# A change to a kernel

A Trainium2 kernel in Tile for eight cores. Each change is traced through the code before it is run; then its result is given, and at the end why.

## The inputs

From the reference program:

~~~python
kernel_name = 'mk_conv_attn_hybrid_d2_conv_nhwc768_r4_7e7bc7'
~~~

The reference program's inputs, by name, type and shape, before any split over the cores:

~~~text
x: bfloat16 [8, 32, 32, 192]
L0_conv_qkv_w: bfloat16 [192, 576]
L0_conv_qkv_b: bfloat16 [576]
L0_conv_proj_w: bfloat16 [192, 192]
L0_conv_proj_b: bfloat16 [192]
L0_conv_rel_pos_h: bfloat16 [63, 16]
L0_conv_rel_pos_w: bfloat16 [63, 16]
L1_attn_Wq: bfloat16 [192, 192]
L1_attn_bq: bfloat16 [192]
L1_attn_Wk: bfloat16 [192, 192]
L1_attn_bk: bfloat16 [192]
L1_attn_Wv: bfloat16 [192, 192]
L1_attn_bv: bfloat16 [192]
L1_ffn_W1: bfloat16 [16, 192, 192]
L1_ffn_b1: bfloat16 [16, 192]
L1_ffn_W2: bfloat16 [16, 192, 192]
L1_ffn_b2: bfloat16 [16, 192]
L1_ffn_Wg: bfloat16 [16, 192]
L1_ffn_bg: bfloat16 [16]
~~~

## The kernel

This version passes the check below. Parts that the changes do not touch are left out, as marked.

~~~python
import ml_dtypes
import numpy as np
from contextlib import ExitStack
import concourse.bass as bass
from concourse import mybir
from concourse.kernels.custom_comms.mesh import tile_mesh_allgather_device
BF = mybir.dt.bfloat16
F32 = mybir.dt.float32
U32 = mybir.dt.uint32
ACTF = mybir.ActivationFunctionType
OP = mybir.AluOpType
def input_shard_spec():
    return {"x": (("core_a", "core_b", "hbm"), None, None, None)}
def consts_np():
# ... lines 15 to 17 left out
    for kt in range(8):
        for q in range(128):
            m = (q % 4) * 4 + kt % 4
            for j in range(4):
                oha[32 * j + 16 + m, kt, q] = 1.0
    c["oha"] = oha.reshape(128, 1024)
    ohb = np.zeros((128, 128))
    for q in range(128):
# ... lines 26 to 36 stand in the diff
            for hf in range(2):
                for m in range(16):
                    qw, kw = 8 * cc + tt, 4 * hf + m % 4 + 8 * (m // 4)
                    ea[qw - kw + 31, tt, cc, hf, m] = 1.0
    c["ea"] = ea.reshape(63, 1024)
    eb = np.zeros((63, 32, 32))
    for qh in range(32):
# ... lines 44 to 58 stand in the diff
    cnp, gmat = consts_np()
    x = ins["x"]
    out = outs[0]
    with ExitStack() as es:
# ... lines 63 to 72 stand in the diff
        def m32(name="m"):
            return mp.tile([128, 512], F32, tag="m", name=name)
        def m16(name="mb"):
            return mp.tile([128, 1024], BF, tag="m", name=name)
        xsb = sb("xsb", [128, 8, 192])
        xv = x[0].rearrange("h w c -> (h w) c").rearrange("(p t) c -> p t c", p=128)
        def const(name, shape):
            arr = cnp[name].astype(ml_dtypes.bfloat16)
            d = nc.inline_tensor(arr, name="c_" + name)
            t = cp.tile(shape, BF, name="k_" + name)
            return d, t
        ident_d, ident = const("ident", [128, 128])
        SY.dma_start(out=ident[:], in_=ident_d[:])
        SY.dma_start(out=xsb[:, 0:4, :], in_=xv[:, 0:4, :])
        S.dma_start(out=xsb[:, 4:8, :], in_=xv[:, 4:8, :])
# ... lines 88 to 91 left out
        S.dma_start(out=relw[:, :, 0:16], in_=ins["L0_conv_rel_pos_w"][:, :].unsqueeze(1).to_broadcast([63, 4, 16]))
        S.dma_start(out=relh[:, :, 0:16], in_=ins["L0_conv_rel_pos_h"][:, :].unsqueeze(1).to_broadcast([63, 4, 16]))
# ... lines 94 to 97 left out
        w1A = sb("w1A", [128, 576])
        w1B = sb("w1B", [65, 576])
        SY.dma_start(out=w1A[:], in_=ins["L0_conv_qkv_w"][0:128, :])
        SY.dma_start(out=w1B[0:64, :], in_=ins["L0_conv_qkv_w"][128:192, :])
        SY.dma_start(out=w1B[64:65, :], in_=ins["L0_conv_qkv_b"][:].unsqueeze(0))
        gm_d = nc.inline_tensor(gmat.astype(np.float32), name="c_gm")
        gmA = cp.tile([128, 192], F32, name="gmA")
# ... lines 105 to 112 stand in the diff
        SY.dma_start(out=ohb[:], in_=ohb_d[:])
        eps5 = cp.tile([128, 1], F32, name="eps5")
        V.memset(eps5[:], 1e-5)
        wtmp = cp.tile([128, 1], F32, name="wtmp")
        S.preload_act_table_set("natural_log_exp_and_others")
        S.activation(wtmp[:], eps5[:], ACTF.Exp)
        ZZ = sb("ZZ", [128, 12288], tag="Z")
# ... lines 120 to 124 left out
            pa = sb(name + "pA", [128, 3, 4, 32])
            pb = sb(name + "pB", [65, 3, 4, 32])
# ... lines 127 to 132 left out
        xnA = sb("xnA", [128, 1024])
        xnB = sb("xnB", [65, 1024])
        G.memset(xnB[64:65, :], 1.0)
        mhalf = cp.tile([128, 8], F32, name="mhalf")
        G.memset(mhalf[:], -0.5)
        wq = pad_alloc("wq")
        wk_ = pad_alloc("wk")
# ... lines 140 to 147 stand in the diff
        Va2 = sb("Va2", [128, 8, 12, 32])
# ... lines 149 to 156 stand in the diff
            T.transpose(xTB[0:64, tt * 128:(tt + 1) * 128], xsb[:, tt, 128:192], ident[:])
        stA = wk.tile([128, 2, 6], F32, tag="gst", name="gstA")
        stB = wk.tile([128, 2, 6], F32, tag="gst", name="gstB")
        gs = wk.tile([128, 4], F32, tag="gs", name="gs")
        for h in range(2):
            V.bn_stats(stA[:, h, :], xTA[:, h * 512:h * 512 + 512])
        mvA = wk.tile([128, 2], F32, tag="gmv", name="mvA")
        V.bn_aggr(mvA[:], stA[:])
        junk = sb("junk", [64, 1024], tag="res")
        S.activation(junk[:], xTB[0:64, :], ACTF.Copy, accum_out=gs[0:64, 2:3])
        S.activation(junk[:], xTB[0:64, :], ACTF.Square, accum_out=gs[0:64, 3:4])
        V.tensor_copy(gs[:, 0:1], mvA[:, 0:1])
        V.scalar_tensor_tensor(gs[:, 1:2], mvA[:, 0:1], mvA[:, 0:1], mvA[:, 1:2], OP.mult, OP.add)
        V.tensor_scalar(gs[0:64, 2:4], gs[0:64, 2:4], 1.0 / 1024, None, OP.mult)
# ... lines 171 to 179 stand in the diff
            var = wk.tile([128, 1], F32, tag="ngv", name="ngv" + nm)
            V.scalar_tensor_tensor(var[0:n, :], g[0:n, 0:1], g[0:n, 0:1], g[0:n, 1:2], OP.mult, OP.subtract)
            lv = wk.tile([128, 1], F32, tag="ngl", name="ngl" + nm)
            S.activation(lv[0:n, :], var[0:n, :], ACTF.Ln, scale=-1.0, bias=eps5[0:n, :])
            rs = wk.tile([128, 1], F32, tag="ngr", name="ngr" + nm)
            S.activation(rs[0:n, :], lv[0:n, :], ACTF.Exp, scale=-0.5)
            nb = wk.tile([128, 1], F32, tag="ngb", name="ngb" + nm)
# ... lines 187 to 200 stand in the diff
                T.matmul(mz[:, h * 512:h * 512 + 512], lhsT=relw[:].rearrange("p a b -> p (a b)"), rhs=ea[:, h * 512:h * 512 + 512], start=True, stop=True)
            za = ZA.rearrange("p a b c d e -> p (a b c) d e")
            for j in range(4):
                r = slice(32 * j, 32 * j + 32)
                S.copy(ZB[r, :, j, :], mh[r, 0:1024].rearrange("p (a m) -> p a m", m=32))
            for h in range(2):
                for j in range(4):
                    r = slice(32 * j, 32 * j + 32)
                    eng = S.copy if (h == 0 and j % 2 == 0) else V.tensor_copy
                    eng(za[r, h * 32:h * 32 + 32, j, 16:32], mz[r, h * 512:h * 512 + 512].rearrange("p (a m) -> p a m", m=16))
# ... lines 211 to 217 stand in the diff
            T.matmul(dst_ps, lhsT=w[1][:, g].rearrange("p j c -> p (j c)"), rhs=sB_[:, c], start=False, stop=True)
        def k1(g, blk):
            ps = m32("k1ps")
            proj_T(ps[:], wk_, g, xnA, xnB, blk)
            c = slice(blk * 512, blk * 512 + 512)
            V.tensor_tensor(Ka[:, g, c], ps[:], oha[:, c], OP.add)
        def q1_parts(g, blk, first=False):
            st = {}
            c = slice(blk * 512, blk * 512 + 512)
            ev = S.copy if first else V.tensor_copy
            def p0():
                ps = m32("q1ps")
                proj_T(ps[:], wq, g, xnA, xnB, blk)
                st["q"] = wk.tile([128, 512], BF, tag="qT", name="qT")
                ev(st["q"][:], ps[:])
# ... lines 233 to 246 stand in the diff
                for qh in range(32):
                    rq = qT[:].rearrange("p (t q) -> p t q", t=4)[:, :, 4 * qh:4 * qh + 4]
                    ro = rb[:].rearrange("p (t q) -> p t q", t=4)[:, :, 4 * qh:4 * qh + 4]
                    T.matmul(ro, lhsT=ZB[:, qh].rearrange("p j m -> p (j m)"), rhs=rq, start=True, stop=True)
                ev(RW[:, g, c], rb[:])
            return [p0, pb, lambda: pa(0), lambda: pa(1)]
        def vproj(dst, sA_, sB_, wvA, wvB, t0):
            ps = m32("vps")
            for u in range(2):
                c = slice((t0 + u) * 128, (t0 + u) * 128 + 128)
                o = ps[:, u * 192:u * 192 + 192]
                T.matmul(o, lhsT=sA_[:, c], rhs=wvA, start=True, stop=False)
                T.matmul(o, lhsT=sB_[:, c], rhs=wvB, start=False, stop=True)
            V.tensor_copy(dst[:, t0:t0 + 2, :, 0:16], ps[:, 0:384].rearrange("p (t h c) -> p t h c", t=2, h=12))
        U_all = {}
        class Stream:
# ... lines 263 to 270 stand in the diff
                    w = self.size
                    self.cur = scp.tile([128, w * 512], F32, tag="sc%d" % w, name="sct")
                    self.pt = pp.tile([128, w * 512], BF, tag="P%d" % w, name="P")
                    self.units = []
                b = len(self.units)
                self.units.append((u, self.cur[:, b * 512:b * 512 + 512], self.pt[:, b * 512:b * 512 + 512]))
                if len(self.units) == self.size:
                    self.flush()
            def flush(self):
# ... lines 280 to 314 stand in the diff
        bgd = Background()
        rcall = sb("rcall", [128, 192], F32)
        def norm_o(g, n, U, O, rc):
            nt = n // 128
            ub = wk.tile([128, 512], BF, tag="ub", name="ub")
            V.tensor_copy(ub[:, 0:n], U[:, 0:n])
            tp = m16("utp")
            for tl in range(nt):
                T.transpose(tp[:, tl * 128:(tl + 1) * 128], ub[:, tl * 128:(tl + 1) * 128], ident[:])
            tv = tp[:, 0:n].rearrange("p (t j c) -> p t j c", t=nt, j=4)
            r4 = rc.rearrange("p (t j o) -> p t j o", t=nt, j=4)
            V.reciprocal(r4, tv[:, :, :, 16:17])
            V.tensor_tensor(O[:, 0:nt, g * 64:(g + 1) * 64].rearrange("p t (j c) -> p t j c", j=4),
# ... lines 328 to 348 stand in the diff
            n = len(tts)
            mv = wk.tile([128, 4, 2], F32, tag="lmv", name="lmv")
            for i, tt in enumerate(tts):
                st = wk.tile([128, 6], F32, tag="lst", name="lst")
                V.bn_stats(st[:], t[:, tt, :])
                V.bn_aggr(mv[:, i, :], st[:])
            ve = wk.tile([128, 4], F32, tag="lve", name="lve")
            V.tensor_scalar(ve[:, 0:n], mv[:, 0:n, 1], 1e-5, None, OP.add)
            rs = wk.tile([128, 4], F32, tag="lrs", name="lrs")
            G.tensor_tensor(rs[:, 0:n], ve[:, 0:n], mhalf[:, 0:n], OP.pow)
            nb = wk.tile([128, 4], F32, tag="lnb", name="lnb")
            V.scalar_tensor_tensor(nb[:, 0:n], mv[:, 0:n, 0], -1.0, rs[:, 0:n], OP.mult, OP.mult)
            for i, tt in enumerate(tts):
                V.tensor_scalar(dst(i), t[:, tt, :], rs[:, i:i + 1], nb[:, i:i + 1], OP.mult, OP.add)
        def to_T(src, dA, dB, co):
            tp = m16("ttp")
# ... lines 365 to 371 left out
        W = {}
        tn = {}
        def post1_parts(blk, O):
            st = {}
            def proj(tp):
                ps = m32("pjp")
                for u in range(2):
                    tl = tp * 2 + u
                    c = slice(tl * 128, tl * 128 + 128)
                    o = ps[:, u * 192:u * 192 + 192]
                    T.matmul(o, lhsT=oTA[:, c], rhs=W["pw"][0][:], start=True, stop=False)
                    T.matmul(o, lhsT=oTB[:, c], rhs=W["pw"][1][:], start=False, stop=True)
                t0 = blk * 4 + tp * 2
                V.tensor_tensor(t1[:, t0:t0 + 2, :].rearrange("p a b -> p (a b)"), ps[:, 0:384],
                                xsb[:, t0:t0 + 2, :].rearrange("p a b -> p (a b)"), OP.add)
            def ln():
                st["tn"] = wk.tile([128, 4, 192], BF, tag="tn", name="tn")
                layernorm(t1, [blk * 4 + i for i in range(4)], lambda i: st["tn"][:, i, :])
            def alloc():
                if blk == 0:
                    tn["A"] = sb("tnA", [128, 1024], tag="xnA")
                    tn["B"] = sb("tnB", [65, 1024], tag="xnB")
                    G.memset(tn["B"][64:65, :], 1.0)
                to_T(lambda tl: st["tn"][:, tl, :], tn["A"], tn["B"], blk * 512)
            return [lambda: to_T(lambda tl: O[:, tl, :], oTA, oTB, 0), lambda: proj(0), lambda: proj(1), ln, alloc]
        Q2, K2 = {}, {}
        def qk2_parts(blk):
            def al():
                Q2[blk] = sb("Q2_%d" % blk, [128, 3, 512], tag="Q0%d" % blk)
                K2[blk] = sb("K2_%d" % blk, [128, 3, 512], tag="Q1%d" % blk)
            def one(g, which):
                if not (blk in Q2):
                    al()
                w, d = (W["k2"], K2) if which == "k" else (W["q2"], Q2)
                ps = m32("qk2")
                proj_T(ps[:], w, g, tn["A"], tn["B"], blk)
                V.tensor_copy(d[blk][:, g, :], ps[:])
            r = []
            for g in range(3):
                r.append(lambda g=g: one(g, "k"))
                r.append(lambda g=g: one(g, "q"))
                if g == 0:
                    for tp in range(2):
                        r.append(lambda tp=tp: vproj(Va2, tn["A"], tn["B"], W["v2"][0][:], W["v2"][1][:], blk * 4 + tp * 2))
            return r
        blocks1 = {0: (0, 512), 1: (512, 512)}
        def scores1(units):
            for pas in range(2):
                for (u, o, _) in units:
                    g, j, kts, blk = u
                    kt = kts[0]
# ... lines 423 to 427 left out
        O1 = {b: wk.tile([128, 4, 192], BF, tag="O", name="O1_%d" % b) for b in range(2)}
# ... lines 429 to 431 left out
        for f in q1_parts(0, 0, True):
            f()
        def wload(name, wap, bap):
            a = sb(name + "A", [128, 192])
            b = sb(name + "B", [65, 192])
            SY.dma_start(out=a[:], in_=wap[0:128, :])
            SY.dma_start(out=b[0:64, :], in_=wap[128:192, :])
# ... lines 439 to 448 stand in the diff
            W["q2s"] = wload("q2", ins["L1_attn_Wq"], ins["L1_attn_bq"])
            W["k2s"] = wload("k2", ins["L1_attn_Wk"], ins["L1_attn_bk"])
            W["v2"] = wload("v2", ins["L1_attn_Wv"], ins["L1_attn_bv"])
            W["wg"] = sb("wgs", [16, 192])
            SY.dma_start(out=W["wg"][:], in_=ins["L1_ffn_Wg"][:, :])
            W["1s"] = load_w("L1_ffn_W1")
            for n in ("b1", "b2"):
                W[n] = sb(n + "s", [16, 192])
                SY.dma_start(out=W[n][:], in_=ins["L1_ffn_" + n][:, :])
            W["bg"] = sb("bgs", [1, 16])
            SY.dma_start(out=W["bg"][:], in_=ins["L1_ffn_bg"][:].unsqueeze(0))
            io_d = nc.inline_tensor(np.tile(np.arange(16, dtype=np.float32), (128, 1)), name="c_iota")
            W["iota"] = cp.tile([128, 16], F32, name="iota16")
            SY.dma_start(out=W["iota"][:], in_=io_d[:])
            W["q2"] = pad_alloc("wq2")
            W["k2"] = pad_alloc("wk2")
            pad_fill(W["q2"], W["q2s"][0], W["q2s"][1], 0)
            pad_fill(W["k2"], W["k2s"][0], W["k2s"][1], 0)
# ... lines 467 to 483 stand in the diff
            ps = m16("wgp")
            T.transpose(ps[:, 0:16], W["wg"][:, 0:128], ident[0:16, 0:16])
            T.transpose(ps[:, 16:32], W["wg"][:, 64:192], ident[0:16, 0:16])
            V.tensor_copy(wgA[:], ps[:, 0:16])
# ... lines 488 to 506 stand in the diff
        bgd.flush()
# ... lines 508 to 514 stand in the diff
                    g, j, kts, blk = u
                    off, n = blocks2[blk]
                    if i >= len(kts):
                        continue
                    kt = kts[i]
                    r = slice(32 * j, 32 * j + 32)
                    k4 = (kt % 4) * 128
                    T.matmul(o[:, i * n:(i + 1) * n], lhsT=K2[kt // 4][r, g, k4:k4 + 128],
                             rhs=Q2[off // 512][r, g, off % 512:off % 512 + n], start=True, stop=True)
        O2 = {b: sb("O2_%d" % b, [128, n // 128, 192]) for b, (_, n) in blocks2.items()}
        s2 = Stream(scores2, float(1.0 / np.sqrt(192.0)), make_av(Va2, blocks2, O2, 96))
        s2.hook = bgd.tick
        res = sb("res", [128, 8, 192], tag="res")
# ... lines 528 to 641 stand in the diff
            tile_mesh_allgather_device(tc, every[:, :, c], res[:, t0:t1_, :].rearrange("p t c -> p (t c)"), "R p f -> S p R f",
                                       replica_groups=GROUP)
            SY.dma_start(out=ov[:, :, c], in_=every[:, :, c])
        def merge(*ls):
            r = []
            n = max(len(l) for l in ls)
# ... lines 648 to 650 left out
                        r.append(l[i])
            return r
        def banks(blk, g, kts):
            off, n = blocks2[blk]
            m = 512 // n
            for k0 in range(0, len(kts), m):
# ... lines 657 to 703 stand in the diff
~~~

## The check

Each version is built for the chip and then run in the instruction-level simulator with its race detector on. The run must end, and the outputs must be finite and agree with the reference within bounds. A version can fail by a data race, a semaphore race, a deadlock, NaN or inf, wrong values, a read of memory that it has not written, or a refusal by the build. The simulator fills memory that was never written with NaN and refuses most reads of bytes that still belong to an earlier tile. Tile gives a tile its slot at its first write; tiles of one tag take their slots in the order in which the code first writes them, while other ready work may be reordered; a deadlock over slots is found when the kernel is built.

## Change 1, to the kernel above

~~~diff
--- before.py
+++ after.py
@@ -26,11 +26,6 @@
         for j in range(4):
             ohb[32 * j + q // 4, q] = 1.0
     c["ohb"] = ohb
-    idq = np.zeros((128, 128))
-    for j in range(4):
-        for d in range(16):
-            idq[32 * j + d, 32 * j + d] = 0.25
-    c["idq"] = idq
     ea = np.zeros((63, 8, 4, 2, 16))
     for tt in range(8):
         for cc in range(4):
@@ -44,15 +39,15 @@
         for kh in range(32):
             eb[qh - kh + 31, qh, kh] = 1.0
     c["eb"] = eb.reshape(63, 1024)
-    sel = np.zeros((16, 24, 128))
-    for i in range(24):
-        for q in range(128):
-            sel[(i * 128 + q) // 192, i, q] = 1.0
-    c["sel"] = sel.reshape(16, 24 * 128)
+    sel = np.zeros((16, 16, 128))
+    for e in range(16):
+        sel[e, e, :] = 1.0
+    c["sel"] = sel.reshape(16, 16 * 128)
     ch = np.arange(192)
     gm = (ch[:, None] // 6 == ch[None, :] // 6) / 6.0
     return c, gm
 GROUP = [list(range(8))]
+PRIO = 120
 def kernel(tc, ins, outs):
     nc = tc.nc
     V, S, G, T, SY = nc.vector, nc.scalar, nc.gpsimd, nc.tensor, nc.sync
@@ -63,10 +58,10 @@
         cp = es.enter_context(tc.sbuf_pool(name="const", bufs=1))
         big = es.enter_context(tc.sbuf_pool(name="big", bufs=1))
         wk = es.enter_context(tc.sbuf_pool(name="work", bufs=2))
-        pp = es.enter_context(tc.sbuf_pool(name="pp", bufs=10))
+        pp = es.enter_context(tc.sbuf_pool(name="pp", bufs=5))
         scp = es.enter_context(tc.psum_pool(name="scp", bufs=1))
         up = es.enter_context(tc.psum_pool(name="up", bufs=1))
-        mp = es.enter_context(tc.psum_pool(name="mp", bufs=2))
+        mp = es.enter_context(tc.psum_pool(name="mp", bufs=1))
         dp = es.enter_context(tc.tile_pool(name="dp", bufs=1, space=bass.MemoryType.DRAM))
         def sb(name, shape, dt=BF, tag=None):
             return big.tile(shape, dt, name=name, tag=tag or name)
@@ -105,8 +100,6 @@
         gmB = cp.tile([64, 192], F32, name="gmB")
         SY.dma_start(out=gmA[:], in_=gm_d[0:128, :])
         SY.dma_start(out=gmB[:], in_=gm_d[128:192, :])
-        idq_d, idq = const("idq", [128, 128])
-        SY.dma_start(out=idq[:], in_=idq_d[:])
         oha_d, oha = const("oha", [128, 1024])
         SY.dma_start(out=oha[:], in_=oha_d[:])
         ohb_d, ohb = const("ohb", [128, 128])
@@ -140,8 +133,10 @@
         pad_fill(wk_, w1A, w1B, 192)
         pad_fill(wq, w1A, w1B, 0)
         G.memset(ZZ[:, 4096:8192].bitcast(U32), 0)
-        Va1 = sb("Va1", [128, 8, 12, 32])
-        G.memset(Va1[:], 1.0)
+        KV = sb("KV", [128, 6144], tag="X1")
+        Va1 = KV[:, 0:3072].rearrange("p (a b c) -> p a b c", a=8, b=12)
+        Ka = KV[:, 3072:6144].rearrange("p (a b) -> p a b", a=3)
+        G.memset(Va1, 1.0)
         oTA = sb("oTA", [128, 512])
         oTB = sb("oTB", [65, 512])
         G.memset(oTB[64:65, :], 1.0)
@@ -149,8 +144,9 @@
         G.memset(Va2[:], 1.0)
         ones1 = cp.tile([1, 128], BF, name="ones1")
         G.memset(ones1[:], 1.0)
-        xTA = m16("xTA")
-        xTB = m16("xTB")
+        px = scp.tile([128, 2048], F32, tag="sc4", name="px")
+        xTA = px[:, 0:512].bitcast(BF)
+        xTB = px[:, 512:1024].bitcast(BF)
         for tt in range(8):
             T.transpose(xTA[:, tt * 128:(tt + 1) * 128], xsb[:, tt, 0:128], ident[:])
         for tt in range(8):
@@ -171,9 +167,8 @@
         gps = up.tile([128, 512], F32, tag="u", name="gps")
         T.matmul(gps[:, 0:2], lhsT=gmA[:, 0:128], rhs=gs[:, 0:2], start=True, stop=False)
         T.matmul(gps[:, 0:2], lhsT=gmB[:, 0:128], rhs=gs[0:64, 2:4], start=False, stop=True)
-        gpb = scp.tile([128, 1024], F32, tag="sc2", name="gpb")
-        T.matmul(gpb[0:64, 0:2], lhsT=gmA[:, 128:192], rhs=gs[:, 0:2], start=True, stop=False)
-        T.matmul(gpb[0:64, 0:2], lhsT=gmB[:, 128:192], rhs=gs[0:64, 2:4], start=False, stop=True)
+        T.matmul(gps[0:64, 4:6], lhsT=gmA[:, 128:192], rhs=gs[:, 0:2], start=True, stop=False)
+        T.matmul(gps[0:64, 4:6], lhsT=gmB[:, 128:192], rhs=gs[0:64, 2:4], start=False, stop=True)
         def norm_coef(n, ps, nm):
             g = wk.tile([128, 2], F32, tag="ngg", name="ngg" + nm)
             V.tensor_copy(g[0:n, :], ps)
@@ -187,14 +182,14 @@
             V.scalar_tensor_tensor(nb[0:n, :], g[0:n, 0:1], -1.0, rs[0:n, :], OP.mult, OP.mult)
             return rs, nb
         rsA, nbA = norm_coef(128, gps[:, 0:2], "A")
-        rsB, nbB = norm_coef(64, gpb[0:64, 0:2], "B")
+        rsB, nbB = norm_coef(64, gps[0:64, 4:6], "B")
         for h in range(2):
             c = slice(h * 512, h * 512 + 512)
             V.tensor_scalar(xnA[:, c], xTA[:, c], rsA[:], nbA[:], OP.mult, OP.add)
             S.activation(xnB[0:64, c], xTB[0:64, c], ACTF.Identity, scale=rsB[0:64, :], bias=nbB[0:64, :])
         def fill_rel():
-            mz = scp.tile([128, 1024], F32, tag="sc2", name="mz")
-            mh = scp.tile([128, 1536], F32, tag="sc3", name="mh")
+            mz = px[:, 1024:2048]
+            mh = scp.tile([128, 1024], F32, tag="sc2", name="mh")
             for h in range(2):
                 T.matmul(mh[:, h * 512:h * 512 + 512], lhsT=relh[:].rearrange("p a b -> p (a b)"), rhs=eb[:, h * 512:h * 512 + 512], start=True, stop=True)
             for h in range(2):
@@ -211,7 +206,6 @@
         fill_rel()
         Qa = [[sb("Qa%d%d" % (a, b), [128, 3, 512], tag="Q%d%d" % (a, b)) for b in range(2)] for a in range(2)]
         RW = sb("RW", [128, 3, 1024])
-        Ka = sb("Ka", [128, 3, 1024])
         def proj_T(dst_ps, w, g, sA_, sB_, blk):
             c = slice(blk * 512, blk * 512 + 512)
             T.matmul(dst_ps, lhsT=w[0][:, g].rearrange("p j c -> p (j c)"), rhs=sA_[:, c], start=True, stop=False)
@@ -233,14 +227,13 @@
             def pa(a):
                 qT = st["q"]
                 ra = m32("ra")
-                T.matmul(ra[:], lhsT=idq[:], rhs=qT[:], start=True, stop=False)
                 for tl in range(4):
                     for cc in range(4):
                         lw = ZA[:, blk * 4 + tl, cc, a].rearrange("p j m -> p (j m)")
                         rq = qT[:, tl * 128:(tl + 1) * 128].rearrange("p (h c) -> p c h", c=4)[:, cc, :]
                         ro = ra[:, tl * 128:(tl + 1) * 128].rearrange("p (h c) -> p c h", c=4)[:, cc, :]
-                        T.matmul(ro, lhsT=lw, rhs=rq, start=False, stop=(tl == 3 and cc == 3))
-                V.tensor_copy(Qa[a][blk][:, g, :], ra[:])
+                        T.matmul(ro, lhsT=lw, rhs=rq, start=True, stop=True)
+                V.scalar_tensor_tensor(Qa[a][blk][:, g, :], qT[:], 0.25, ra[:], OP.mult, OP.add)
             def pb():
                 qT = st["q"]
                 rb = m32("rb")
@@ -263,8 +256,9 @@
             def __init__(self, scores, scale, av):
                 self.scores, self.scale, self.av = scores, scale, av
                 self.cur = None
-                self.size = 3
+                self.size = 4
                 self.hist = []
+                self.ready = []
                 self.hook = None
             def bank(self, u):
                 if self.cur is None:
@@ -280,35 +274,39 @@
                 if self.cur is None:
                     return
                 w = len(self.units) * 512
-                with tc.high_priority(offset=400):
+                with tc.high_priority(offset=PRIO):
                     self.scores(self.units)
                     S.activation(self.pt[:, 0:w], self.cur[:, 0:w], ACTF.Exp, scale=self.scale)
                 self.hist.append(self.units)
                 self.cur = None
-                self.size = 5 - self.size
-                while len(self.hist) > 2:
-                    self.av(self.hist.pop(0))
+                self.size = 6 - self.size
+                self.emit_av(1)
                 if self.hook:
                     self.hook()
+            def emit_av(self, keep):
+                while len(self.hist) > keep:
+                    self.ready += self.hist.pop(0)
+                while len(self.ready) >= 4 or (keep == 0 and self.ready):
+                    self.av(self.ready[:4])
+                    self.ready = self.ready[4:]
             def drain(self):
                 self.flush()
-                while self.hist:
-                    self.av(self.hist.pop(0))
+                self.emit_av(0)
         class Background:
             def __init__(self):
                 self.q = []
                 self.credit = 0.0
                 self.rate = 0.0
             def add(self, fns, n):
-                self.flush()
-                self.q = list(fns)
+                self.q += list(fns)
                 self.rate = len(self.q) / float(max(n, 1))
-                self.credit = 0.0
             def tick(self):
                 self.credit += self.rate
                 while self.q and self.credit >= 1.0:
                     self.q.pop(0)()
                     self.credit -= 1.0
+                if not self.q:
+                    self.credit = 0.0
             def flush(self):
                 while self.q:
                     self.q.pop(0)()
@@ -328,21 +326,24 @@
                             tv[:, :, :, 0:16], r4.to_broadcast([128, nt, 4, 16]), OP.mult)
         def make_av(Va, blocks, Os, rc0):
             def av(units):
-                for (u, _, p) in units:
-                    g, j, kts, blk = u
-                    off, n = blocks[blk]
-                    key = (blk, g)
-                    if key not in U_all:
-                        U_all[key] = [up.tile([128, 512], F32, tag="u", name="U"), 0]
-                    ent = U_all[key]
-                    for i, kt in enumerate(kts):
+                for i in range(max(len(u[0][2]) for u in units)):
+                    for (u, _, p) in units:
+                        g, j, kts, blk = u
+                        off, n = blocks[blk]
+                        key = (blk, g)
+                        if i >= len(kts):
+                            continue
+                        if key not in U_all:
+                            U_all[key] = [up.tile([128, 512], F32, tag="u", name="U"), 0]
+                        ent = U_all[key]
+                        kt = kts[i]
                         T.matmul(ent[0][32 * j:32 * j + 32, 0:n], lhsT=Va[:, kt, 4 * g + j, :], rhs=p[:, i * n:(i + 1) * n],
                                  start=(kt == 0), stop=(kt == 7))
                         ent[1] += 1
-                    if ent[1] == 32:
-                        c = rc0 + (off // 128) * 12 + g * 4 * (n // 128)
-                        norm_o(g, n, ent[0], Os[blk], rcall[:, c:c + 4 * (n // 128)])
-                        del U_all[key]
+                        if ent[1] == 32:
+                            c = rc0 + (off // 128) * 12 + g * 4 * (n // 128)
+                            norm_o(g, n, ent[0], Os[blk], rcall[:, c:c + 4 * (n // 128)])
+                            del U_all[key]
             return av
         t1 = sb("t1", [128, 8, 192], F32)
         def layernorm(t, tts, dst):
@@ -439,10 +440,11 @@
             SY.dma_start(out=b[64:65, :], in_=bap[:].unsqueeze(0))
             return a, b
         def load_w(n):
-            a = sb(n + "sA", [128, 16, 192], tag="WsA")
-            b = sb(n + "sB", [64, 16, 192], tag="WsB")
-            SY.dma_start(out=a[:], in_=ins[n][:, 0:128, :].rearrange("e h d -> h e d"))
-            SY.dma_start(out=b[:], in_=ins[n][:, 128:192, :].rearrange("e h d -> h e d"))
+            ab = sb(n + "s", [128, 24, 192], tag="X2")
+            a, b = ab[:, 0:16, :], ab[:, 16:24, :]
+            SY.dma_start(out=a, in_=ins[n][:, 0:128, :].rearrange("e h d -> h e d"))
+            for hf in range(2):
+                SY.dma_start(out=b[64 * hf:64 * hf + 64, :, :], in_=ins[n][8 * hf:8 * hf + 8, 128:192, :].rearrange("e h d -> h e d"))
             return a, b
         def loads2():
             W["pw"] = wload("pw", ins["L0_conv_proj_w"], ins["L0_conv_proj_b"])
@@ -467,17 +469,25 @@
         loads2()
         W1p = sb("W1p", [128, 24, 192])
         W2p = sb("W2p", [128, 24, 192])
-        def wtrans(key, dst, i0):
-            if key not in W:
-                W[key] = load_w("L1_ffn_W2")
-            ps = m16("wtp")
-            fa = W[key][0][:].rearrange("p e d -> p (e d)")
-            fb = W[key][1][:].rearrange("p e d -> p (e d)")
-            for u in range(4):
-                i = i0 + u
-                T.transpose(ps[:, u * 192:u * 192 + 128], fa[:, i * 128:(i + 1) * 128], ident[:])
-                T.transpose(ps[:, u * 192 + 128:u * 192 + 192], fb[:, i * 128:(i + 1) * 128], ident[0:64, 0:64])
-            V.tensor_copy(dst[:, i0:i0 + 4, :].rearrange("p a b -> p (a b)"), ps[:, 0:768])
+        def wt_parts(key, name, dst):
+            def get():
+                if key not in W:
+                    W[key] = load_w(name)
+                return W[key]
+            def pA(i0):
+                ps = m16("wtp")
+                fa = get()[0].rearrange("p e d -> p (e d)")
+                for u in range(4):
+                    T.transpose(ps[:, u * 128:u * 128 + 128], fa[:, (i0 + u) * 128:(i0 + u + 1) * 128], ident[:])
+                V.tensor_copy(dst[:, i0:i0 + 4, 0:128], ps[:, 0:512].rearrange("p (a b) -> p a b", a=4))
+            def pB(i0):
+                ps = m16("wtp")
+                fb = get()[1].rearrange("p e d -> p (e d)")
+                for u in range(4):
+                    T.transpose(ps[:, u * 128:u * 128 + 128], fb[:, (i0 + u) * 128:(i0 + u + 1) * 128], ident[:])
+                V.tensor_copy(dst[:].rearrange("p (hf i) c -> p i hf c", hf=2)[:, i0:i0 + 4, :, 128:192],
+                              ps[:, 0:512].rearrange("p (i hf c) -> p i hf c", i=4, hf=2))
+            return [lambda i0=i0: pA(i0) for i0 in range(0, 24, 4)] + [lambda i0=i0: pB(i0) for i0 in range(0, 12, 4)]
         wgA = sb("wgA", [128, 16])
         wgB = sb("wgB", [128, 16])
         def wg_trans():
@@ -488,19 +498,19 @@
             V.tensor_copy(wgB[:], ps[:, 16:32])
         wvA, wvB = w1A[:, 384:576], w1B[:, 384:576]
         vp = [lambda t0=t0: vproj(Va1, xnA, xnB, wvA, wvB, t0) for t0 in (0, 2, 4, 6)]
-        wt1 = [lambda i0=i0: wtrans("1s", W1p, i0) for i0 in range(0, 24, 4)]
-        wt2 = [lambda i0=i0: wtrans("2s", W2p, i0) for i0 in range(0, 24, 4)]
+        wt1 = wt_parts("1s", "L1_ffn_W1", W1p)
+        wt2 = wt_parts("2s", "L1_ffn_W2", W2p)
         prep = {
             (0, 0): vp[0:1] + [lambda: k1(0, 1)] + vp[1:] + [lambda: k1(1, 0)] + q1_parts(1, 0) + [lambda: k1(1, 1)],
-            (0, 1): [lambda: k1(2, 0)] + q1_parts(2, 0) + [lambda: k1(2, 1)] + wt1[0:3],
-            (0, 2): q1_parts(0, 1) + wt1[3:] + [wg_trans],
-            (1, 0): q1_parts(1, 1) + post1_parts(0, O1[0]),
-            (1, 1): q1_parts(2, 1) + qk2_parts(0),
-            (1, 2): wt2,
+            (0, 1): [lambda: k1(2, 0)] + q1_parts(2, 0) + [lambda: k1(2, 1)],
+            (0, 2): q1_parts(0, 1) + [wg_trans],
+            (1, 0): q1_parts(1, 1) + q1_parts(2, 1),
+            (1, 1): post1_parts(0, O1[0]),
+            (1, 2): qk2_parts(0),
         }
         for blk in range(2):
             for g in range(3):
-                bgd.add(prep[(blk, g)], 11)
+                bgd.add(prep[(blk, g)], 9)
                 for kt in range(8):
                     for j in range(4):
                         s1.bank((g, j, [kt], blk))
@@ -508,7 +518,7 @@
         s1.drain()
         for f in post1_parts(1, O1[1]) + qk2_parts(1):
             f()
-        blocks2 = {0: (0, 512), 1: (512, 256), 2: (768, 128), 3: (896, 128)}
+        blocks2 = {0: (0, 256), 1: (256, 256), 2: (512, 256), 3: (768, 128), 4: (896, 128)}
         def scores2(units):
             for i in range(max(len(u[0][2]) for u in units)):
                 for (u, o, _) in units:
@@ -528,114 +538,110 @@
         every = sb("every", [128, 8, 1536], tag="Z")
         hpre = sb("hpre", [128, 8, 192])
         hx = sb("hx", [128, 8, 256], tag="hx")
-        W["sel"] = sb("sel", [16, 24, 128], tag="RW")
+        W["sel"] = sb("sel", [16, 16, 128], tag="RW")
         sel_d = nc.inline_tensor(cnp["sel"].astype(ml_dtypes.bfloat16), name="c_sel")
         SY.dma_start(out=W["sel"][:].rearrange("a b c -> a (b c)"), in_=sel_d[:])
-        mcount = [0]
-        maskTs = {}
-        mdram = {}
-        def trans3(src, ev):
-            tp = m16("t3")
-            for s, c0 in enumerate((0, 128, 64)):
-                T.transpose(tp[:, s * 128:(s + 1) * 128], src[:, c0:c0 + 128], ident[:])
-            Sx = wk.tile([128, 3, 128], BF, tag="Sx", name="Sx")
-            ev(Sx[:].rearrange("p a b -> p (a b)"), tp[:, 0:384])
-            return Sx
-        def mask_dma(tt):
-            mcount[0] += 1
-            M = sb("M", [128, 8, 3, 128], tag=("Ka", "Va1")[mcount[0] % 2])
-            d = mdram[tt]
-            ts = d.tensor if hasattr(d, "tensor") else d
-            SY.dma_start(out=M[:, :, 0, :], in_=bass.AP(ts, d.offset, [[0, 128], [256, 8], [1, 128]]))
-            SY.dma_start(out=M[:, :, 2, :], in_=bass.AP(ts, d.offset + 128, [[0, 128], [256, 8], [1, 128]]))
-            for hh in range(2):
-                SY.dma_start(out=M[64 * hh:64 * hh + 64, :, 1, :], in_=bass.AP(ts, d.offset + 128 * hh, [[0, 64], [256, 8], [1, 128]]))
-            return M
-        def mult_M(Sx, M, tg):
-            mT = sb("mT", [128, 24, 128], tag=tg)
-            V.tensor_tensor(mT[:].rearrange("p (m s) t -> p m (s t)", m=8),
-                            Sx[:].rearrange("p s t -> p (s t)").unsqueeze(1).to_broadcast([128, 8, 384]),
-                            M[:].rearrange("p m s t -> p m (s t)"), OP.mult)
-            return mT
-        def mult_pe(Sx, maskT, tg):
-            mT = sb("mT", [128, 24, 128], tag=tg)
-            for m in range(8):
-                ps = m32("mb")
-                for s in range(3):
-                    T.matmul(ps[:, s * 128:(s + 1) * 128], lhsT=W["sel"][:, 3 * m + s, :], rhs=maskT[0:16, :], start=True, stop=True)
-                V.tensor_tensor(mT[:, 3 * m:3 * m + 3, :], ps[:, 0:384].rearrange("p (s t) -> p s t", s=3), Sx[:], OP.mult)
-            return mT
-        def moe(mT, Wp, maskT, bs):
-            ps = m32("moe")
-            for i in range(24):
-                T.matmul(ps[:, 0:192], lhsT=mT[:, i, :], rhs=Wp[:, i, :], start=(i == 0), stop=False)
-            T.matmul(ps[:, 0:192], lhsT=maskT[0:16, :], rhs=bs[:], start=False, stop=True)
-            return ps
-        def ffnA_parts(tt, blk, last=False):
-            off, n = blocks2[blk]
+        def ffn(b, last=False):
+            off, n = blocks2[b]
+            nt = n // 128
+            t0 = off // 128
+            tts = list(range(t0, t0 + nt))
             st = {}
+            def trans3(src, ev):
+                tp = m16("t3")
+                for i in range(nt):
+                    for s, c0 in enumerate((0, 128, 64)):
+                        T.transpose(tp[:, s * n + i * 128:s * n + (i + 1) * 128], src(i)[:, c0:c0 + 128], ident[:])
+                Sx = wk.tile([128, 3, 256], BF, tag="Sx", name="Sx")
+                ev(Sx[:, :, 0:n], tp[:, 0:3 * n].rearrange("p (s t) -> p s t", s=3))
+                return Sx
+            def mask_mult(tg):
+                Sx, M = st["S"], st["M"]
+                mT = sb("mT", [128, 8, 3, 256], tag=tg)
+                Mv = M[:, :, 0:n].rearrange("p (m two) t -> p m two t", two=2)
+                def mul(eng, r, s, par):
+                    k = r.stop - r.start
+                    eng.tensor_tensor(mT[r, :, s, 0:n], Sx[r, s, 0:n].unsqueeze(1).to_broadcast([k, 8, n]), Mv[r, :, par, :], OP.mult)
+                mul(G, slice(0, 64), 1, 0)
+                mul(G, slice(64, 128), 1, 1)
+                mul(V, slice(0, 128), 0, 0)
+                mul(V, slice(0, 128), 2, 1)
+                st["mT"] = mT
+            def moe(i, Wp, bs):
+                ps = m32("moe")
+                mT = st["mT"]
+                for k in range(24):
+                    T.matmul(ps[:, 0:192], lhsT=mT[:, k // 3, k % 3, i * 128:(i + 1) * 128], rhs=Wp[:, k, :], start=(k == 0), stop=False)
+                T.matmul(ps[:, 0:192], lhsT=st["maskT"][:, i * 128:(i + 1) * 128], rhs=bs[:], start=False, stop=True)
+                return ps
+            def load_M():
+                M = wk.tile([128, 16, 256], BF, tag="M", name="M", bufs=2)
+                d = st["md"]
+                ts = d.tensor if hasattr(d, "tensor") else d
+                SY.dma_start(out=M[:, :, 0:n], in_=bass.AP(ts, d.offset, [[0, 128], [n, 16], [1, n]]))
+                st["M"] = M
             def a0():
-                tl = tt - off // 128
-                V.tensor_tensor(t1[:, tt, :], t1[:, tt, :], O2[blk][:, tl, :], OP.add)
-                tx = wk.tile([128, 256], BF, tag="tnx", name="tnx")
-                layernorm(t1, [tt], lambda i: tx[:, 0:192])
-                V.tensor_copy(tx[:, 192:256], tx[:, 0:64])
-                st["S"] = trans3(tx, V.tensor_copy)
+                V.tensor_tensor(t1[:, t0:t0 + nt, :], t1[:, t0:t0 + nt, :], O2[b][:], OP.add)
+                tx = wk.tile([128, 2, 256], BF, tag="tnx", name="tnx")
+                layernorm(t1, tts, lambda i: tx[:, i, 0:192])
+                V.tensor_copy(tx[:, 0:nt, 192:256], tx[:, 0:nt, 0:64])
+                st["S"] = trans3(lambda i: tx[:, i, :], V.tensor_copy)
             def a1():
                 Sx = st["S"]
                 lp = m32("lg")
-                T.matmul(lp[:, 0:16], lhsT=Sx[:, 0, :], rhs=wgA[:], start=True, stop=False)
-                T.matmul(lp[:, 0:16], lhsT=Sx[64:128, 2, :], rhs=wgB[64:128, :], start=False, stop=False)
-                T.matmul(lp[:, 0:16], lhsT=ones1[:], rhs=W["bg"][:], start=False, stop=True)
-                lg = wk.tile([128, 16], F32, tag="lgs", name="lgs")
-                V.tensor_copy(lg[:], lp[:, 0:16])
-                mx = wk.tile([128, 8], F32, tag="mx", name="mx")
-                ix = wk.tile([128, 8], U32, tag="ix", name="ix")
-                V.max_with_indices(mx[:], ix[:], lg[:])
-                xf = wk.tile([128, 1], F32, tag="xf", name="xf")
-                V.tensor_copy(xf[:], ix[:, 0:1])
-                mk = wk.tile([128, 16], BF, tag="mk", name="mk")
-                V.tensor_scalar(mk[:], W["iota"][:], xf[:], None, OP.is_equal)
+                for i in range(nt):
+                    c = slice(i * 128, i * 128 + 128)
+                    o = lp[:, i * 16:i * 16 + 16]
+                    T.matmul(o, lhsT=Sx[:, 0, c], rhs=wgA[:], start=True, stop=False)
+                    T.matmul(o, lhsT=Sx[64:128, 2, c], rhs=wgB[64:128, :], start=False, stop=False)
+                    T.matmul(o, lhsT=ones1[:], rhs=W["bg"][:], start=False, stop=True)
+                lg = wk.tile([128, 2, 16], F32, tag="lgs", name="lgs")
+                V.tensor_copy(lg[:, 0:nt, :].rearrange("p a b -> p (a b)"), lp[:, 0:16 * nt])
+                mk = wk.tile([128, 2, 16], BF, tag="mk", name="mk")
+                for i in range(nt):
+                    mx = wk.tile([128, 8], F32, tag="mx", name="mx")
+                    ix = wk.tile([128, 8], U32, tag="ix", name="ix")
+                    V.max_with_indices(mx[:], ix[:], lg[:, i, :])
+                    xf = wk.tile([128, 1], F32, tag="xf", name="xf")
+                    V.tensor_copy(xf[:], ix[:, 0:1])
+                    V.tensor_scalar(mk[:, i, :], W["iota"][:], xf[:], None, OP.is_equal)
                 mtp = m16("mtp")
-                T.transpose(mtp[0:16, 0:128], mk[:], ident[:])
-                maskT = wk.tile([16, 128], BF, tag="maskT%d" % tt, name="maskT", bufs=1)
-                V.tensor_copy(maskT[:], mtp[0:16, 0:128])
-                maskTs[tt] = maskT
-                if not last:
-                    d = dp.tile([16, 128], BF, tag="md%d" % tt, name="md%d" % tt)
-                    SY.dma_start(out=d[:], in_=maskT[:])
-                    mdram[tt] = d[:]
-                    st["M"] = mask_dma(tt)
-            def a2():
+                for i in range(nt):
+                    T.transpose(mtp[0:16, i * 128:(i + 1) * 128], mk[:, i, :], ident[:])
+                maskT = wk.tile([16, 256], BF, tag="maskT%d" % b, name="maskT", bufs=1)
+                V.tensor_copy(maskT[:, 0:n], mtp[0:16, 0:n])
+                st["maskT"] = maskT
                 if last:
-                    st["mT"] = mult_pe(st["S"], maskTs[tt], "WsA")
+                    mb = scp.tile([128, 2048], F32, tag="sc4", name="mb")
+                    for e in range(16):
+                        T.matmul(mb[:, e * 128:(e + 1) * 128], lhsT=W["sel"][:, e, :], rhs=maskT[:, 0:128], start=True, stop=True)
+                    M = wk.tile([128, 16, 256], BF, tag="M", name="M", bufs=2)
+                    for h in range(2):
+                        S.copy(M[:, h * 8:h * 8 + 8, 0:128], mb[:, h * 1024:h * 1024 + 1024].rearrange("p (e t) -> p e t", e=8))
+                    st["M"] = M
                 else:
-                    st["mT"] = mult_M(st["S"], st["M"], "WsA")
-            def a3():
-                hp = moe(st["mT"], W1p, maskTs[tt], W["b1"])
+                    d = dp.tile([16, n], BF, tag="md%d" % b, name="md%d" % b)
+                    SY.dma_start(out=d[:], in_=maskT[:, 0:n])
+                    st["md"] = d[:]
+                    load_M()
+            def a3(i):
+                hp = moe(i, W1p, W["b1"])
                 if last:
-                    S.activation(hx[:, tt, 0:192], hp[:, 0:192], ACTF.Gelu)
+                    S.activation(hx[:, t0 + i, 0:192], hp[:, 0:192], ACTF.Gelu)
                 else:
-                    V.tensor_copy(hpre[:, tt, :], hp[:, 0:192])
-            return [a0, a1, a2, a3]
+                    V.tensor_copy(hpre[:, t0 + i, :], hp[:, 0:192])
+            def b0():
+                G.tensor_copy(hx[:, t0:t0 + nt, 192:256], hx[:, t0:t0 + nt, 0:64])
+                st["S"] = trans3(lambda i: hx[:, t0 + i, :], V.tensor_copy)
+            def b2(i):
+                yp = moe(i, W2p, W["b2"])
+                V.tensor_tensor(res[:, t0 + i, :], yp[:, 0:192], t1[:, t0 + i, :], OP.add)
+            A = [a0, a1]
+            B = [lambda: mask_mult("X1")] + [lambda i=i: a3(i) for i in range(nt)]
+            C = [b0, lambda: mask_mult("X2")] + [lambda i=i: b2(i) for i in range(nt)]
+            return A, B, C, (load_M if not last else (lambda: None))
         def gelu(t0, t1_):
             S.activation(hx[:, t0:t1_, 0:192], hpre[:, t0:t1_, :], ACTF.Gelu)
-        def ffnB_parts(tt, last=False):
-            st = {}
-            def b0():
-                G.tensor_copy(hx[:, tt, 192:256], hx[:, tt, 0:64])
-                st["S"] = trans3(hx[:, tt, :], V.tensor_copy)
-                if not last:
-                    st["M"] = mask_dma(tt)
-            def b1():
-                if last:
-                    st["mT"] = mult_pe(st["S"], maskTs[tt], "WsB")
-                else:
-                    st["mT"] = mult_M(st["S"], st["M"], "WsB")
-            def b2():
-                yp = moe(st["mT"], W2p, maskTs[tt], W["b2"])
-                V.tensor_tensor(res[:, tt, :], yp[:, 0:192], t1[:, tt, :], OP.add)
-            return [b0, b1, b2]
         ov = out[:, :, :, :].rearrange("r h w c -> r (h w c)").rearrange("r (p f) -> p r f", p=128)
         def gather(t0, t1_):
             c = slice(t0 * 192, t1_ * 192)
@@ -657,47 +663,33 @@
                 for j in range(4):
                     s2.bank((g, j, kts[k0:k0 + m], blk))
         lo, hi = [0, 1, 2, 3], [4, 5, 6, 7]
+        nop = lambda: None
+        F = {b: ffn(b, b == 4) for b in range(5)}
+        bgd.add(wt1 + wt2, 16)
         banks(0, 0, lo)
-        banks(0, 1, lo)
         banks(0, 0, hi)
-        banks(0, 1, hi)
+        banks(0, 1, lo + hi)
         banks(0, 2, lo + hi)
-        f0 = []
-        for tt in range(4):
-            f0 += ffnA_parts(tt, 0)
-        f0 += [lambda: gelu(0, 4)]
-        for tt in range(4):
-            f0 += ffnB_parts(tt)
-        f0 += [lambda: gather(0, 4)]
-        banks(1, 0, lo)
-        bgd.add(f0, 22)
-        banks(1, 0, hi)
-        banks(1, 1, lo + hi)
-        banks(1, 2, lo + hi)
-        f1 = []
-        for tt in (4, 5):
-            f1 += ffnA_parts(tt, 1)
-        f1 += [lambda: gelu(4, 6)]
-        for tt in (4, 5):
-            f1 += ffnB_parts(tt)
-        f1 += [lambda: gather(4, 6)]
-        banks(2, 0, lo + hi)
-        bgd.flush()
-        bgd.add(f1, 14)
-        banks(2, 1, lo + hi)
+        bgd.add(F[0][0] + [nop] * 3 + F[0][1], 14)
+        for g in range(3):
+            banks(1, g, lo + hi)
+        bgd.add(F[1][0] + [nop] * 3 + F[1][1] + [lambda: gelu(0, 4), F[0][3]], 10)
+        for g in range(2):
+            banks(2, g, lo + hi)
+        bgd.add(F[0][2] + [F[1][3]] + F[1][2] + [lambda: gather(0, 4)], 6)
         banks(2, 2, lo + hi)
-        banks(3, 0, lo + hi)
-        banks(3, 1, lo + hi)
-        banks(3, 2, lo + hi)
+        bgd.add(F[2][0] + [nop] * 3 + F[2][1], 8)
+        for g in range(3):
+            banks(3, g, lo + hi)
+        bgd.add(F[3][0] + [nop] * 3 + [lambda: gelu(4, 6), F[2][3]] + F[3][1] + F[2][2] + [lambda: gather(4, 6)], 8)
+        for g in range(3):
+            banks(4, g, lo + hi)
         s2.drain()
         bgd.flush()
-        for f in ffnA_parts(6, 2):
-            f()
-        for f in ffnA_parts(7, 3, True):
+        for f in F[4][0]:
             f()
         gelu(6, 7)
-        for f in ffnB_parts(7, True):
-            f()
-        for f in ffnB_parts(6):
+        F[3][3]()
+        for f in F[4][1] + F[3][2] + F[4][2]:
             f()
         gather(6, 8)
~~~

### Trace

1. Inventory, in the diff's order.
- Constants: `idq` goes; `sel` becomes [16,16,128]; `PRIO = 120`.
- Pools: `pp` 10→5 buffers, `mp` 2→1.
- `KV` (tag X1) holds `Va1` and `Ka`.
- `px` (tag sc4, 4 banks) holds `xTA`, `xTB` and `mz`; `gpb` moves into `gps[0:64, 4:6]`; `mh` shrinks to 2 banks.
- `pa` drops the identity matmul and adds `0.25*qT` on VectorE.
- Stream sizes become 4/2, with a `ready` list; `Background.add` no longer flushes; `av` loops kt outside units.
- `load_w` packs A and B in tag X2; `wt_parts` replaces `wtrans`.
- `prep` and `blocks2` change; the FFN works per block with `M`, `mT`, `Sx`; the final schedule is new.

2. PSUM space. sc4 takes 4 banks, sc2 2, `u` 1, `m` 1: exactly 8. `mh[r, 0:1024]` was all that was read of the old 1536 columns, so its new width covers the reads.

3. SBUF. P4 is 5×4096 B and P2 is 5×2048 B, 30 KiB against 50 KiB before. `M` adds 2×8192 B; `Sx` and `tnx` add about 2.5 KiB. X1 is 12288 B (`Va1` plus `Ka` as before), X2 12288 B (the two old Ws tags). The total falls.

4. `px`. `px[:, 0:512].bitcast(BF)` is 1024 bf16, one bank; `xTB` is bank 1; `mz` is banks 2–3. Each transpose writes 128 even, aligned elements. Stream's first sc4 tile is written after `fill_rel`, so the code order px, cur, …, mb has no cycle.

5. `gps` now carries two groups. Does the second `start=True` damage the first? The Trainium skill's PSUM page says the flag clears written-bits over the bank and quadrants, not data; group one has already ended with `stop=True`. Its values survive, and Tile orders the reads.

6. `pa`. Previously row 32j+d (d<16) got 0.25·q; now all rows do. Are rows 32j+16.. of `qT` zero? The fill is not shown, but `Ka = ps + oha` relies on zero padding in `wk_`, made by the same `pad_alloc` and `pad_fill` as `wq`. The one-hot rows thus gain nothing. The 16 matmuls cover disjoint strided columns, each with `start=True`; clearing bits leaves earlier columns' data, as in `pb`. The VectorE instruction has one PSUM input, which is legal.

7. `up` has one buffer. Can one `av` batch straddle two keys, writing a second U before the first ends? A stage 1 key has 32 units, a stage 2 key 16 (n=256) or 8 (n=128). `self.ready[:4]` always takes 4, so batches are aligned and hold j=0..3 of one key. `start=(kt == 0)` is per quadrant 32j. No straddle arises.

8. `add` without flush: is anything emitted after its reader? Stage 1, (0,0): 11 items, rate 1.222; flushes end at units 4, 6, 10, 12, 16, …, 30, ten ticks. Tick 1 emits `vp[0]`, tick 2 `k1(0,1)` (kt 4 starts at unit 16), tick 3 `vp[1]`; kt 2 (units 8–11) reaches `av` at flush 5. Tick 4 emits `vp[2]`, tick 5 `vp[3]` and `k1(1,0)`. Ticks 9 or 10 finish `k1(1,1)`. The flush at 34, the first with g=1, comes later. Ordered.

9. Later stage 1 windows have 11, 11, 10, 11, 11 ticks and 6, 5, 8, 5, 8 items at n=9, so each queue empties, rounding allowed for. `q1(0,1)` precedes unit 96. `post1_parts(0)` follows the last block-0 `norm_o`. `tn` reuses xnA's tag only after `q1(2,1)`. The printed `bgd.flush()` closes the stage.

10. Stage 2: can `a0` read `O2[b]` before `norm_o` wrote it? Block 0 is 48 units, 16 ticks, and 18 weight parts at 1.125 finish exactly. In `flush`, `emit_av(1)` comes before the hook, so the flush after unit 48 emits units 44–47 and `norm_o`, and only then can tick 17 run. F[1] has rate 1 and runs `a0` on its first tick; that same flush first emits units up to 95. For F[2], 10 items at 10/6 may leave `gather` for rounding, but the next flush emits block 2's last batch before any tick. F[3] closes likewise after unit 168; F[4] starts after `s2.drain()` and `bgd.flush()`.

11. Gelu order: `gelu(0, 4)` follows F[0] and F[1]'s `a3`; `gelu(4, 6)` follows F[2]'s; `gelu(6, 7)` follows F[3]'s, with F[4] writing tile 7 of `hx` directly. Every C part comes after its gelu.

12. `M` with 2 slots: order M0, M1, M0', M1', M2, M3, M2', M4, M3'. Before M4, M3 is consumed by F[3] B; before M3', M2' by F[2] C. At the end only M4 and M3' live. `mT` uses X1 for A-side, X2 for C-side, each consumed before the next in code. `Sx` holds at most two. KV's last reader precedes the first X1 `mT`; W1 then W2 precede the first X2 `mT`. No slot cycle appears.

13. `mp` at one buffer: `lp` is copied to `lg` before `mtp`; `ra`, `rb`, `moe`, `utp`, `wtp` are each evacuated before the next tile in code. The end of `to_T` is left out; only its one `tp` is printed.

14. Weights: partitions 64hf+c of b hold expert 8hf+e', so chunk i of fb belongs to `dst` chunk 12hf+i. `"p (hf i) c -> p i hf c"` with hf=2 gives that, columns 128:192. `pA` covers 24 chunks.

15. Masks: chunk 3m+s holds expert 2m for s=0, expert 2m+1 for s=2, and s=1 splits at partition 64. The four `mul` calls use par 0, 1, 0, 1 accordingly; `Sx` s=1 takes columns 128:256, whose last 64 are the copied 0:64. GpSimd reads SBUF only. For the last block `sel[e, e, :] = 1` puts `maskT[e]` on every partition; `mb` is four banks, four experts each.

16. `rcall`'s last column is 96+84+8+4 = 192, in bounds. `load_M` strides `[n,16],[1,n]` match `[16, n]`.

17. Weighing: no failing line is found. The riskiest change is the background queue without flush, where `a0` reads `O2`; `self.emit_av(1)` ahead of the hook closes it. Residual risk lies in the left-out part of `to_T` with one PSUM slot, and in builder limits not shown. The forecast is a pass.

Verdict before the run: it passes the check (chance of passing: 83 in 100).

### Result

The version passed the check.

## Why change 1 passed

A near version deadlocked:

~~~text
concourse.bass_interp.DeadlockException: Deadlock detected!
Tile every_1849 (needed by I-3126, InstRemoteDMABroadcastHostgenTriggerAnt from custom_comms/mesh.py::135) is waiting for a slot of tag 'Z' of pool 'big' (bufs=1); all of that tag's slots are held by ZZ_149.
Tile xTB_180 (needed by I-189, InstMatmult from kernel.py::152) is waiting for a slot of tag 'm' of pool 'mp' (bufs=1); all of that tag's slots are held by xTA_179.
Tile mz_240 (needed by I-244, InstMatmult from kernel.py::196) is waiting for a slot of tag 'sc2' of pool 'scp' (bufs=1); all of that tag's slots are held by gpb_213.
[cut]
~~~

From that version to this one (the hunks that bear on the fault; 4 others are left out):

~~~diff
--- before.py
+++ after.py
@@ -183,5 +183,5 @@
             return rs, nb
         rsA, nbA = norm_coef(128, gps[:, 0:2], "A")
-        rsB, nbB = norm_coef(64, gpb[0:64, 0:2], "B")
+        rsB, nbB = norm_coef(64, gps[0:64, 4:6], "B")
         for h in range(2):
             c = slice(h * 512, h * 512 + 512)
~~~

The easiest place to break is the prologue, because the change cuts `mp` to one buffer. In the near version `xTA` and `xTB` both used tag `m`, as do the two `m16` lines that change 1 removes; the hunk that moves them is not among those printed, and the message gives the near version's side. The message shows `xTB_180` waiting for the only slot, held by `xTA_179`.

That wait is a cycle. `xTA` is read last by `V.tensor_scalar(xnA[:, c], xTA[:, c], rsA[:], nbA[:], ...)`. `rsA` needs `gps`, whose second matmul reads `gs[0:64, 2:4]`, and those sums come from `xTB`.

Here one tile prevents it: `px` takes a single slot, of tag `sc4`, and `xTA = px[:, 0:512].bitcast(BF)` and `xTB = px[:, 512:1024].bitcast(BF)` are separate banks of it. `mz = px[:, 1024:2048]` uses the other two.

The `mz_240` wait on `gpb_213` likely only follows: `gpb` also read the `xTB` sums, and its reader stood before `mz` in code. Here the group sits in `gps[0:64, 4:6]`, and `mh` is the prologue's only `sc2` tile. The `ZZ_149` wait likely follows too.

In the kernel before change 1, `prep` put the write of `tnA`, tag `xnA`, before `q1_parts(2, 1)` read `xnA`. With one buffer in `mp` that order looks like a second cycle, since the tile `ttp` of tag `m` would wait for a read that itself needs tag `m`. The near version's `prep` is not printed, and the printed part of the message does not name such a wait. Here `q1_parts(2, 1)` comes first. The rule, each tag's tiles first written in code order and a slot kept until its last access, is given with the check and Tile's release.

On a chip. No chip run of this version is shown, and a pass in the simulator leaves that open.

The trace in hindsight. The forecast was right. Step 4 decided most of it: it places `xTA`, `xTB` and `mz` in separate banks of `px` and finds no slot cycle. It does not say what two tiles of tag `m` would have done with one buffer. Step 9 closes the second danger with "`tn` reuses xnA's tag only after `q1(2,1)`". Step 17 instead ranked the `O2` read as riskiest; its ordering argument in step 10 recounts correctly.



Step 6 relied on the unprinted pad fill, and step 13 on the unprinted end of `to_T`. The pass settles that neither fails this check.

To carry over. When a pool is cut to one buffer, check for each tag whether a tile's last reader depends on data from the next tile of that tag; if so that order deadlocks, and separate slots or one shared tile, as here, prevent it.
